# A change to a kernel

A Trainium2 kernel in raw Bass. Each change is traced through the code before it is run; then its result is given, and at the end why.

## The inputs

From the reference program:

~~~python
kernel_name = 'mk_xattn_ffn_d2_seqx_r4_22eaa5'
~~~

The reference program's inputs, by name, type and shape:

~~~text
x: float32 [4, 1024, 256]
ctx_1024: float32 [4, 77, 256]
mask_1x1xSxS2_fk1: float32 [1, 1, 1024, 77]
mask_Bx1xSxS2_bk1: bool [4, 1, 1024, 77]
L0_xattn_wq_w: float32 [256, 256]
L0_xattn_wq_b: float32 [256]
L0_xattn_wk_w: float32 [256, 256]
L0_xattn_wk_b: float32 [256]
L0_xattn_wv_w: float32 [256, 256]
L0_xattn_wv_b: float32 [256]
L0_xattn_wo_w: float32 [256, 256]
L0_xattn_wo_b: float32 [256]
L0_ffn_router: float32 [256, 8]
L0_ffn_experts_gate: float32 [8, 256, 128]
L0_ffn_experts_up: float32 [8, 256, 128]
L0_ffn_experts_down: float32 [8, 128, 256]
L0_ffn_shared_gate: float32 [256, 256]
L0_ffn_shared_up: float32 [256, 256]
L0_ffn_shared_down: float32 [256, 256]
L1_xattn_Wq: float32 [256, 256]
L1_xattn_bq: float32 [256]
L1_xattn_Wk: float32 [256, 256]
L1_xattn_bk: float32 [256]
L1_xattn_Wv: float32 [256, 256]
L1_xattn_bv: float32 [256]
L1_xattn_Wo: float32 [256, 256]
L1_xattn_bo: float32 [256]
L1_ffn_ln1_g: float32 [256]
L1_ffn_ln1_b: float32 [256]
L1_ffn_w1: float32 [1024, 256]
L1_ffn_b1: float32 [1024]
L1_ffn_ln2_g: float32 [1024]
L1_ffn_ln2_b: float32 [1024]
L1_ffn_w2: float32 [256, 1024]
L1_ffn_b2: float32 [256]
~~~

## The kernel

This version passes the check below. Parts that the changes do not touch are left out, as marked.

~~~python
from contextlib import ExitStack
import numpy as np
import concourse.bass as bass
from concourse import mybir
F32 = mybir.dt.float32
F32R = mybir.dt.float32r
BF16 = mybir.dt.bfloat16
U8 = mybir.dt.uint8
ALU = mybir.AluOpType
ACT = mybir.ActivationFunctionType
AX = mybir.AxisListType
P = 128
B, SQ, D = 4, 1024, 256
# ... lines 14 to 17 left out
T = B * SQ // P
# ... lines 19 to 56 left out
def count(eng, sem, n):
    if n > 0:
        eng.wait_ge(sem, n)
# ... lines 60 to 84 left out
def factors(dve, sb, tiles, v, y, n, s_y, s_f, to=("rs", "nm")):
# ... lines 86 to 126 left out
def diagonal(pool, sb, t, done):
    pool.tensor_scalar(sb["dg"][t % 2][:], sb["ident"][:], sb["sa"][:, 2, t:t + 1], 1.0, ALU.mult,
# ... lines 129 to 151 left out
def keys_phase(nc, dram, sb):
    with ExitStack() as ctx:
# ... lines 154 to 164 left out
        pst = lambda n, s: ctx.enter_context(nc.psum_tensor(n + sb["tag"], s, F32))
# ... lines 166 to 189 left out
        def _(pool):
# ... lines 191 to 193 left out
            pool.memset(sb["ident"][:], 0.0).then_inc(s_c, 1)
# ... lines 195 to 215 left out
            pool.affine_select(out=sb["ident"][:], in_=sb["ident"][:], compare_op=ALU.not_equal, fill=1.0,
# ... lines 217 to 230 left out
        def _(act):
# ... lines 232 to 239 left out
            for b in range(B):
# ... lines 241 to 243 left out
                act.activation(rep[b % 2][:, :, 0:HG * SK].rearrange("p g (a n) -> p g a n", n=SK),
                               c.broadcast_to([P, G, HG, SK]), ACT.Copy)
                act.activation(rep[b % 2][:, :, HG * SK:CK * P], sb["ctx"][:, :, 0:CK * P - HG * SK],
                               ACT.Copy).then_inc(s_rep, 1)
# ... lines 248 to 274 left out
            dve.wait_ge(sb["x_in"][0], 16)
            for t in range(TB):
                last = dve.bn_stats(st[:, t, :], sb["x"][:, t, :])
            last.then_inc(s_bn, 1)
            values(2)
            dve.wait_ge(s_bn, 1)
            for t in range(TB):
                last = dve.bn_aggr(sb["mv"][:, t, :], st[:, t, :])
            last.then_inc(s_bn, 1)
            dve.wait_ge(s_bn, 2)
            variance(dve, sb, first, vr[:], s_var)
            values(3)
            factors(dve, sb, first, vr[:], yr[:], 0, s_y, s_f)
        @block.tensor
        def _(pe):
            pe.wait_ge(s_bvb, 1)
            for k in range(G):
                mm = pe.matmul(po[:, 0:D], bvb[:, k, :], aw[:, k, 3 * D:4 * D], start=(k == 0), stop=(k == G - 1))
            mm.then_inc(s_bo, 1)
            for g in range(G):
                for k in range(G):
                    mm = pe.matmul(pk[:, g, 0:B * SK], aw[:, k, D + g * P:D + (g + 1) * P], sb["ctx"][:, k, :],
                                   start=(k == 0), stop=(k == G - 1))
                mm.then_inc(s_kt, 1)
            for b in range(B):
                pe.wait_ge(s_rep, b + 1)
                if b >= 2:
                    pe.wait_ge(s_vb, b - 1)
                for c in range(CK):
                    h = first_pair(c) * QH
                    for k in range(G):
                        wv = aw[:, k, 2 * D:3 * D].rearrange("p (g w) -> p g w", g=G)[:, :, h:h + P // 2]
                        mm = pe.matmul(pv[:, b % 2, c * P:(c + 1) * P], rep[b % 2][:, k, c * P:(c + 1) * P],
                                       wv, start=(k == 0), stop=(k == G - 1))
                mm.then_inc(s_v, 1)
def weight_piece(sb, low, n):
    if n < CH:
        return sb["W"][:, n, low * G * D:(low + 1) * G * D].rearrange("p (k d) -> p k d", d=D)
    c = 2 * (n - CH)
    return sb["W"][:, c:c + 2, 2 * G * D + low * D:2 * G * D + (low + 1) * D]
def raw_part(sb, n):
    return sb["rep"][n // 2][:, (n % 2) * PIECE:(n % 2 + 1) * PIECE].rearrange("p (k d) -> p k d", d=D)
def raw_piece(dram, n):
    if n < CH:
        return dram["gu"][:, n * D:(n + 1) * D].rearrange("(k p) d -> p k d", p=P)
    c = 2 * (n - CH)
    return dram["dn"][c * P:(c + 2) * P, :].rearrange("(c p) d -> p c d", p=P)
def attention_phase(nc, dram, sb, layer):
    tag = sb["tag"]
    spent, sb["spent"] = sb["spent"] if layer else [], [] if layer else sb["spent"]
    with ExitStack() as ctx:
        sem = lambda n: taken(ctx, nc, sb, n + tag)
        sbt = lambda n, s, d=F32: ctx.enter_context(nc.sbuf_tensor(n + tag, s, d))
        pst = lambda n, s, d=F32: ctx.enter_context(nc.psum_tensor(n + tag, s, d))
        (early_st, early_mv, factor_step, powers_ok, gathered, padded, logged, refined, normed, xt_ps, xt_sb, q_ps, q_sb, scored, masked, maxed, shifted, exped, pt_ps, pt_sb,
         weighed, recips, o_norm, projected, biased, added, stated) = (sem(n) for n in (
             "early_st", "early_mv", "factor_step", "powers_ok", "gathered", "padded", "logged", "refined", "normed", "xt_ps", "xt_sb", "q_ps", "q_sb", "scored", "masked", "maxed", "shifted",
             "exped", "pt_ps", "pt_sb", "weighed", "recips", "o_norm", "projected", "biased", "added", "stated"))
        if layer == 1:
            (x_normed, x_step, x_biased, rows_ok, x_max, x_unit, x_inverse, x_round, x_diag) = (sem(n) for n in (
                "x_normed", "x_step", "x_biased", "rows_ok", "x_max", "x_unit", "x_inverse", "x_round", "x_diag"))
            first_joined = sem("first_joined")
        NS = HG * SK
        QS = HQ * SK
        chunks = [(g, c) for g in range(G) for c in range(CK)]
        J = -(-len(chunks) // 4)
        pair = lambda n, s: [sbt(f"{n}{i}", s) for i in range(2)]
        turned = sb["sx"][1][:].rearrange("p j d -> p (j d)")
        xn, xt = ([turned[:, (2 * n + i) * D:(2 * n + i + 1) * D] for i in range(2)] for n in range(2))
        q, ot, rc = (pair(n, [P, D]) for n in ("q", "ot", "rc"))
        sm = pair("sm", [P, G, NS])
        mx = pair("mx", [P, G, HG])
        pr = pair("pr", [P, G, CK * P])
        if layer == 0:
            spare = sb["V1"][:].rearrange("p b g c w -> p (b g c w)").rearrange("p (u n w) -> p u n w", u=2, w=P)
            pt = [spare[:, i, :, :] for i in range(2)]
        else:
            pt = [buffer[:].rearrange("p (n w) -> p n w", w=P) for buffer in sb["rep"]]
        st = pair("st", [P, 6])
        pA = pst("pA", [P, 512])
# ... lines 355 to 360 stand in the diff
                "first_step", "abs_sums", "abs_total", "quant_step", "clipped", "y_in"))
            s_scaled = sem("scaled")
            rowsum, wsc, wabs = sbt("w_rowsum", [P, 4]), sbt("w_scale", [P, 2]), sbt("w_abs", [P, 2])
            halves = [slice(i * HID, (i + 1) * HID) for i in range(2)]
            yb = [sb["ha"][:, a * TB:(a + 1) * TB, :] for a in range(TOPK)]
            raw = [sb[n][:].rearrange("p k n -> p (k n)") for n in ("w1", "w2")]
            rounded = [sb[n][:].rearrange("p k n -> p (k n)") for n in ("q1", "q2")]
            ABS, TOTAL, ROWS = (4, 5, 6, 7), 8, (9, 10, 12, 13, 14, 15)
            SCALES, CLIPS, ROUNDS = (24, 25, 28, 29), (26, 27, 30, 31), (27, 28, 31, 32)
            UNITS, ROUND_X, JOINS = (24, 25, 26, 27), (28, 29), (-1, 1, 3, 5)
        block = ctx.enter_context(nc.Block())
        aw, bqkv, bo = sb["aw"][layer], sb["bqkv"][layer], sb["bo"][layer]
        X, K, V, sel, MV = sb["x"], sb["K"], sb["V"], sb["sel"], sb["mv"]
        batch = lambda b: slice(b * TB, (b + 1) * TB)
        four = lambda n: slice(n * ST, (n + 1) * ST)
        own_norm, mlp_norm = ("rs", "nm"), ("rs_x", "nm_x")
        if layer == 0:
            turns = [(batch(b), -1 if b == 1 else TB * (b - 1), own_norm) for b in range(1, B)]
        else:
            turns = [(slice(AHEAD, ST), -3, own_norm), (slice(ST, TB), -1, own_norm)]
            turns += [(four(n), ST * n - 5, own_norm) for n in range(TB // ST, T // ST)]
            turns += [(four(n), ST * n + 5, mlp_norm) for n in range(T // ST - 1)]
            turns.sort(key=lambda turn: turn[1])
        turned_by = lambda t, to: max([n + 1 for n, (of, _, what) in enumerate(turns) if what == to and of.start <= t],
                                      default=0)
        FIRST = turns[0][0].start
        def normed_at(t):
            return [t - TB - 2] if 0 <= t - TB - 2 < XT else []
        vr = [sbt(f"var{b}", [P, TB]) for b in range(len(turns))]
        powers = sbt("powers", [P, TB])
        early = sbt("early", [P, T, 6])
        def ahead(t):
            if layer == 0:
                n, many = (TB + 2 * (t + 4), 2) if t < 0 else (2 * TB + t, 1)
                return [n + i for i in range(many) if n + i < T]
            if t in (-3, -1):
                return list(range(AHEAD, ST) if t == -3 else range(ST, TB))
            return [TB + t] if 0 <= t < T - TB else []
        of_chunks = lambda j: range(4 * j, min(4 * j + 4, len(chunks)))
        rounds = [[(h + r, h) for h in range(PAIRS)] for r in range(2)]
        @block.sync
        def _(sp):
            if layer == 0:
                rows = lambda ap: ap.rearrange("(k p) n -> p k n", p=P)
                sp.dma_start(sb["rt"][:], rows(dram["rt"])).then_inc(sb["moe_in"], 16)
                sp.dma_start(sb["aw"][1][:], rows(dram["aw"][1])).then_inc(sb["att_in"][1], 16)
                sp.dma_start(sb["m1"][:], rows(dram["m1"])).then_inc(sb["att_in"][1], 16)
                sp.wait_ge(sb["zeros_ok"], 1)
                blocks = NE * REGION // GW // ZEROINGS
                for n in range(max(ZEROINGS, PIECES)):
                    if n < PIECES:
                        if n >= RAW:
                            sp.wait_ge(sb["split_low"], n - RAW + 1)
                        sp.dma_start(raw_part(sb, n % RAW), raw_piece(dram, n)).then_inc(sb["raw_in"][n % RAW], 16)
                    if n < ZEROINGS:
                        sp.wait_ge(added, n + 1)
                        sp.dma_start(dram["slots"][n * blocks * GW:(n + 1) * blocks * GW, :]
                                     .rearrange("(n p j) d -> p n (j d)", p=P, j=ST),
                                     sb["sx"][0][:].rearrange("p (a j) d -> p a (j d)", a=1).broadcast_to([P, blocks, ST * ROW])
                                     ).then_inc(sb["zeroed"], 16)
                sp.wait_ge(sb["zeroed"], 16 * ZEROINGS)
            else:
                rows = lambda ap: ap.rearrange("(k p) n -> p k n", p=P)
                for a in range(TOPK):
                    sp.dma_start(yb[a], mixed_rows(dram, a, TB, TB)).then_inc(y_in, 16)
                for name in ("w1", "w2"):
                    sp.dma_start(sb[name][:], rows(dram[name])).then_inc(sb["w_in"], 16)
                for name in MLP_ROWS:
                    sp.dma_start(sb[name][:], dram[name].broadcast_to(list(sb[name].shape))).then_inc(sb["mlp_in"], 16)
        @block.gpsimd
        def _(pool):
            clear_spent(pool, spent)
            for u in range(2):
                pool.memset(pr[u][:, :, NS:CK * P], 0.0).then_inc(padded, 1)
            pool.memset(powers[:], -0.5).then_inc(powers_ok, 1)
            def shift(t, u, g):
                pool.wait_ge(maxed, G * t + g + 1)
                heads = sm[u][:, g, :].rearrange("p (h k) -> p h k", k=SK)
                pool.tensor_tensor(heads, heads,
                                   mx[u][:, g, :].rearrange("p (h a) -> p h a", a=1).broadcast_to([P, HG, SK]),
# ... lines 441 to 465 left out
                if a == 0:
                    pool.wait_ge(sb["y_in"][2], 16 * TOPK)
                else:
                    pool.wait_ge(first_joined, ST - AHEAD + 1 + a)
                pool.tensor_tensor(of, of, sb["rep"][a][:, 0:ST * D], ALU.add).then_inc(first_joined, 1)
            def rows_of(t):
                if t == ROWS[0]:
                    pool.wait_ge(sb["mlp_in"], 16 * len(MLP_ROWS))
                    pool.wait_ge(s_q, 2)
                    pool.tensor_scalar(sb["clip"][:], sb["wsi"][:], 1e-5, None, ALU.mult).then_inc(rows_ok, 1)
                for n, name in enumerate(("g1", "c1")):
                    if t == ROWS[n]:
                        pool.tensor_scalar(sb[name][:], sb[name][:], sb["wsi"][:, 0:1], None, ALU.mult).then_inc(rows_ok, 1)
                for n in range(4):
                    if t == ROWS[2 + n]:
                        row = sb[("g2", "c2")[n // 2]][:, n % 2 * 512:(n % 2 + 1) * 512]
                        pool.tensor_scalar(row, row, sb["wsi"][:, 1:2], None, ALU.mult).then_inc(rows_ok, 1)
            def between(t):
                if t in JOINS:
                    join(JOINS.index(t), 0)
                rows_of(t)
                for n in normed_at(t - 1):
                    pool.wait_ge(x_normed, n + 1)
                    offset_x(pool, sb, n, x_biased)
                if t in ROUND_X:
                    pool.wait_ge(x_inverse, 1)
                    for n in range(2):
                        round_x(pool, sb, 2 * ROUND_X.index(t) + n, x_round)
            def behind(t):
                if t in JOINS:
                    join(JOINS.index(t), 1)
                for b, a, when in ((2, 0, 0), (2, 1, 2), (3, 0, 4), (3, 1, 6)):
                    if t == when:
                        fetch(pool, dram, sb, b, a)
                for n in normed_at(t - 1):
                    if n == 0:
                        pool.wait_ge(rows_ok, 3)
                    pool.wait_ge(x_normed, n + 1)
                    scale_x(pool, sb, n, x_step)
                    shift_x(pool, sb, n, 2 * n + 1, x_step)
                if t == T:
                    for n in range(READY):
                        diagonal(pool, sb, n, x_diag)
            def open_norms(t):
                for n, (of, turn, to) in enumerate(turns):
                    if t == turn:
                        if to == own_norm:
                            pool.wait_ge(early_mv, of.stop - FIRST)
                        else:
                            pool.wait_ge(gathered, of.stop)
                        open_norm(pool, sb, of, vr[n][:, 0:of.stop - of.start], factor_step, to)
            def close_norms(t):
                for n, (of, turn, to) in enumerate(turns):
                    if t == turn + 1:
                        if n == 0:
                            pool.wait_ge(powers_ok, 1)
                        wide = of.stop - of.start
                        close_norm(pool, sb, of, vr[n][:, 0:wide], powers[:, 0:wide], n, factor_step, to)
            def step(t, u, has):
                if has(1):
                    shift(t + 1, 1 - u, 0)
                close_norms(t)
                if layer == 1:
                    between(t)
                if has(1):
                    shift(t + 1, 1 - u, 1)
                    bias(t + 1)
                if layer == 1:
                    behind(t)
                if layer == 1 and t == -3:
                    second_pair()
                    second_half(0)
                if layer == 1 and t == -2:
                    second_half(1)
                if layer == 0 and 0 <= t - SPLIT_FROM < PIECES:
                    residue(t - SPLIT_FROM)
                open_norms(t)
            lay_out_steps(step, 3, 1)
        @block.tensor
        def _(pe):
# ... lines 546 to 554 stand in the diff
                count(pe, q_sb, t)
                for g in range(G):
                    for k in range(G):
                        mm = pe.matmul(pA[:, D + g * P:D + (g + 1) * P], aw[:, k, g * P:(g + 1) * P],
                                       xt[u][:, k * P:(k + 1) * P], start=(k == 0), stop=(k == G - 1),
                                       skip_group_check=True)
                mm.then_inc(q_ps, 1)
            def scores(t, u):
                pe.wait_ge(q_sb, t + 1)
                count(pe, masked, G * t)
                for g in range(G):
                    for r in range(ROWS_OF_HEADS):
                        own = slice(r * QH, (r + 1) * QH)
                        mm = pe.matmul(pS[:, r, g * QS:(g + 1) * QS], q[u][own, g * P:(g + 1) * P],
                                       K[own, t // TB, g, :], start=True, stop=True, skip_group_check=True)
                mm.then_inc(scored, 1)
            def turn_p(t, u, j):
                if j == 0:
                    if t == 0:
                        pe.wait_ge(padded, 2)
# ... lines 575 to 580 stand in the diff
                    mm = pe.transpose(pT[:, (J * t + j) % 2, (n % 4) * P:(n % 4 + 1) * P],
                                      pr[u][:, g, c * P:(c + 1) * P], sb["ident"][:])
                mm.then_inc(pt_ps, 1)
            def weigh(t, u):
                count(pe, added, t)
                for g in range(G):
                    pe.wait_ge(pt_sb, J * t + g + 2)
                    for r in range(2):
                        for what in range(2):
                            for c, h in rounds[r]:
                                own = slice(h * QH, (h + 1) * QH)
                                of = slice((h - first_pair(c)) * QH, (h - first_pair(c) + 1) * QH)
                                left = sel[:, c, of] if what else V[:, t // TB, g, c, of]
                                at = what * D + g * P
                                mm = pe.matmul(pO[own, at:at + P], left, pt[u][:, g * CK + c, :],
                                               start=(g == 0 and r == 0 and what == 0), stop=(r == 1),
                                               skip_group_check=True)
                mm.then_inc(weighed, 1)
            def project(t, u):
                pe.wait_ge(o_norm, t + 1)
                for k in range(G):
                    mm = pe.matmul(pO[:, 0:D], ot[u][:, k * P:(k + 1) * P], aw[:, k, 3 * D:4 * D],
                                   start=(k == 0), stop=(k == G - 1), skip_group_check=True)
                mm.then_inc(projected, 1)
            def total():
                pe.wait_ge(s_abs, len(ABS))
                pe.matmul(pA[:, 0:4], sb["ones"][:], rowsum[:], start=True, stop=True).then_inc(s_tot, 1)
                pe.wait_ge(s_q, 1)
            def step(t, u, has):
                if has(0):
                    turn_p(t, u, 0)
                    turn_p(t, u, 1)
                if has(2):
# ... lines 614 to 626 stand in the diff
                    weigh(t, u)
            lay_out_steps(step, 4, 1)
        @block.scalar
        def _(act):
            if layer == 0:
                act.preload_act_table_set("natural_log_exp_and_others")
            def norm(t, u):
                count(act, factor_step, 4 * turned_by(t, own_norm))
                count(act, xt_ps, t - 1)
                act.activation(xn[u], X[:, t, :], ACT.Identity, scale=sb["rs"][:, t:t + 1],
                               bias=sb["nm"][:, t:t + 1]).then_inc(normed, 1)
# ... lines 638 to 644 stand in the diff
                    count(act, pt_ps, J * (t - 1))
                act.activation(pr[u][:, g, 0:NS], sm[u][:, g, :], ACT.Exp).then_inc(exped, 1)
            def pt_out(t, u, j):
                if j == 0:
                    count(act, weighed, t - 1)
                act.wait_ge(pt_ps, J * t + j + 1)
                if layer == 1 and t == 0 and j == 0:
                    act.wait_ge(first_joined, ST - AHEAD + 1 + TOPK)
                lo, n = 4 * j, len(of_chunks(j))
                act.activation(pt[u][:, lo:lo + n, :].rearrange("p n t -> p (n t)"),
                               pT[:, (J * t + j) % 2, 0:n * P], ACT.Copy).then_inc(pt_sb, 1)
            def inverse(t, u):
                act.wait_ge(weighed, t + 1)
                act.activation(rc[u][:], pO[:, D:2 * D], ACT.Ln).then_inc(logged, 1)
                act.wait_ge(logged, t + 1)
                act.activation(rc[u][:], rc[u][:], ACT.Exp, scale=-1.0).then_inc(recips, 1)
            def round_weights(n):
                act.wait_ge(sb["raw_in"][n % RAW], 16 * (n // RAW + 1))
                act.activation(weight_piece(sb, 0, n), raw_part(sb, n % RAW), ACT.Copy).then_inc(sb["split_high"], 1)
            def step(t, u, has):
                if has(-1):
                    inverse(t - 1, 1 - u)
                if layer == 0 and 0 <= t - SPLIT_FROM < PIECES:
                    round_weights(t - SPLIT_FROM)
                if has(0):
                    pt_out(t, u, 0)
                    pt_out(t, u, 1)
                    pt_out(t, u, 2)
                if has(1):
                    exp(t + 1, 1 - u, 0)
                if has(3):
                    xt_out(t + 3, 1 - u)
                if has(1):
                    exp(t + 1, 1 - u, 1)
                if has(4):
                    norm(t + 4, u)
            def with_weights(t, u, has):
                step(t, u, has)
                if layer == 1:
                    for n in normed_at(t):
                        if n == 0:
                            act.wait_ge(joined, ST * TOPK)
                        act.wait_ge(factor_step, 4 * turned_by(n, mlp_norm))
                        norm_x(act, sb, n, x_normed)
                    if t in ABS:
                        n, half = ABS.index(t) // 2, halves[ABS.index(t) % 2]
                        act.wait_ge(sb["w_in"], 2 * 16)
                        act.activation(rounded[n][:, half], raw[n][:, half], ACT.Abs,
                                       accum_out=rowsum[:, ABS.index(t):ABS.index(t) + 1]).then_inc(s_abs, 1)
                    if t in ROUNDS:
                        n, half = ROUNDS.index(t) // 2, halves[ROUNDS.index(t) % 2]
                        act.wait_ge(s_clip, ROUNDS.index(t) + 1)
                        act.wait_ge(s_abs, len(ABS))
                        act.activation(rounded[n][:, half], raw[n][:, half], ACT.Copy, bias=-MAGIC)
            lay_out_steps(with_weights, 4, 1)
        @block.vector
        def _(dve):
            def mask(t, u, g):
                dve.wait_ge(scored, t + 1)
                count(dve, exped, G * (t - 2) + g + 1)
                if layer == 1 and t % TB == 0 and g == 0:
                    dve.wait_ge(s_m, 2 * (t // TB) + 2)
                every = sb["mask"][:, t if layer else t % TB, :].rearrange("p (a b k) -> p a b k", a=1, b=1)
                dve.tensor_tensor(sm[u][:, g, :].rearrange("p (b h k) -> p b h k", b=ROWS_OF_HEADS, k=SK),
                                  pS[:, :, g * QS:(g + 1) * QS].rearrange("p b (h k) -> p b h k", k=SK),
                                  every.broadcast_to([P, ROWS_OF_HEADS, HQ, SK]),
                                  ALU.min if layer else ALU.add).then_inc(masked, 1)
            def largest(t, u, g):
                dve.wait_ge(masked, G * t + g + 1)
                dve.tensor_reduce(mx[u][:, g, :], sm[u][:, g, :].rearrange("p (h k) -> p h k", k=SK),
                                  AX.X, ALU.max).then_inc(maxed, 1)
            def q_out(t, u):
                dve.wait_ge(q_ps, t + 1)
                count(dve, scored, t - 1)
                dve.tensor_tensor(q[u][:].rearrange("p (g n) -> p g n", g=G),
                                  pA[:, D:2 * D].rearrange("p (g n) -> p g n", g=G),
                                  bqkv[:, 0, :].rearrange("p (g a) -> p g a", a=1).broadcast_to([P, G, P]),
                                  ALU.add).then_inc(q_sb, 1)
            def refine(t, u):
                dve.wait_ge(recips, t + 1)
# ... lines 725 to 728 left out
            def normalise(t, u):
                count(dve, projected, t - 1)
# ... lines 731 to 763 left out
            def scales():
                dve.wait_ge(s_tot, 1)
                dve.tensor_reduce(wabs[:], pA[:, 0:4].rearrange("p (n h) -> p n h", h=2), AX.X, ALU.add).then_inc(s_q, 1)
# ... lines 767 to 828 left out
def moe_phase(nc, dram, sb):
    tag = sb["tag"]
    spent, sb["spent"] = sb["spent"], []
    with ExitStack() as ctx:
        sem = lambda n: taken(ctx, nc, sb, n + tag)
        sbt = lambda n, s, d=F32: ctx.enter_context(nc.sbuf_tensor(n + tag, s, d))
        pst = lambda n, s, d=F32: ctx.enter_context(nc.psum_tensor(n + tag, s, d))
# ... lines 836 to 960 left out
        def _(pe):
# ... lines 962 to 964 left out
            def turn(g, u, j, opening=False):
# ... lines 966 to 970 left out
                for k in range(G):
                    mm = pe.transpose(to[:, k * P:(k + 1) * P], rows[u][:, j, k * P:(k + 1) * P], sb["ident"][:])
# ... lines 973 to 979 left out
            def route_back(g):
                pe.wait_ge(l_sb, g + 1)
                for j in range(ST):
                    mm = pe.transpose(pL[:, j * P:(j + 1) * P], lg[:, j * P:(j + 1) * P], sb["ident"][:])
# ... lines 984 to 1054 left out
            def quad_turn(q, h, u):
                pe.wait_ge(loaded[u], 16 * (h + 1))
                pe.wait_ge(q_low, 2 * q + 1)
                for k in range(G):
                    for j in range(ST):
                        mm = pe.transpose(bX[k][:, j * P:(j + 1) * P], sx[u][:, j, k * P:(k + 1) * P], sb["ident"][:])
# ... lines 1061 to 1116 left out
        def _(act):
# ... lines 1118 to 1125 left out
            def x_high(g, u, j, opening=False):
                act.wait_ge(xt_ps, ST * g + j + 1)
                of = first_bank[j] if opening else pX[:, 0:D]
                act.activation(xh[u][:, :, j * P:(j + 1) * P], of.rearrange("p (k n) -> p k n", k=G),
                               ACT.Copy).then_inc(xh_ok, 1)
            def logits_out(g):
                act.wait_ge(l_ps, g + 1)
                act.activation(lg[:], pL[:], ACT.Copy).then_inc(l_sb, 1)
            def replicate(b):
                c = sb["ctx"][:, :, b * SK:(b + 1) * SK].rearrange("p g (a n) -> p g a n", a=1)
                act.activation(copies[b].rearrange("p g (a n) -> p g a n", n=SK), c.broadcast_to([P, G, TURNS, SK]),
                               ACT.Copy).then_inc(s_rep, 1)
# ... lines 1138 to 1144 left out
            def high(s, c):
# ... lines 1146 to 1148 left out
                act.activation(hh[c][:], hf[c][:], ACT.Copy).then_inc(hh_ok, 1)
# ... lines 1150 to 1180 left out
            def quad_high(q, u, k):
                act.wait_ge(q_turned, 2 * q + k + 1)
                act.activation(xh[u][:, k, :], bX[k][:], ACT.Copy).then_inc(q_high, 1)
            weights_at = {}
            def gate_up_weights(q, u):
                at = weights_at[q] = act.value_load(tab_w[0:1, q:q + 1], min_val=0, max_val=(NE - 1) * WC)
                act.wait_ge(q_gated, q + 1)
                act.activation(wb[u][:, 0:2 * G * D], flat_w[:, bass.ds(at, 2 * G * D)], ACT.Copy).then_inc(q_wg, 1)
            def down_weights(q, u):
                at = weights_at.pop(q)
                act.wait_ge(q_down, q + 1)
                act.activation(wb[u][:, 2 * G * D:WC], flat_w[:, bass.ds(at + 2 * G * D, 2 * D)], ACT.Copy).then_inc(q_wd, 1)
# ... lines 1193 to 1195 left out
            def quad_hh(q, u):
                act.wait_ge(q_mixed, q + 3)
                act.wait_ge(q_down, q + 1)
                act.activation(hh[u][:], hf[u][:], ACT.Copy).then_inc(q_hh, 1)
# ... lines 1200 to 1452 left out
def mlp_phase(nc, dram, sb):
    with ExitStack() as ctx:
        sem = lambda n: ctx.enter_context(nc.semaphore(n + "_m"))
        sbt = lambda n, s, d=F32: ctx.enter_context(nc.sbuf_tensor(n + "_m", s, d))
        pst = lambda n, s, d=F32: ctx.enter_context(nc.psum_tensor(n + "_m", s, d))
# ... lines 1458 to 1478 left out
        pA = pst("pA", [P, 2, D])
# ... lines 1480 to 1532 left out
        def _(pe):
            def turn_x(p):
                count(pe, qx_ok, 2 * p + 2 - QUAD)
                count(pe, qat_sb, p)
                for n in range(2):
                    for k in range(G):
                        mm = pe.transpose(pA[:, n, k * P:(k + 1) * P], ha[:, 2 * p + n, k * P:(k + 1) * P], sb["ident"][:])
                mm.then_inc(qat_ps, 1)
            def offset(t, u):
                count(pe, diag_ok, t + 1 - READY)
                count(pe, gelu_ok, t - 1)
# ... lines 1544 to 1554 left out
            def turn_h(t, u):
                pe.wait_ge(qh_ok, t + 1)
                count(pe, qct_sb, t)
                for k in range(KH):
                    mm = pe.transpose(pC[:, k * P:(k + 1) * P], hn[u][:, k * P:(k + 1) * P], sb["ident"][:])
                mm.then_inc(qct_ps, 1)
            def down(t, u):
                pe.wait_ge(qct_sb, t + 1)
                count(pe, y_ok, t)
# ... lines 1564 to 1566 left out
            def step(t, u, has):
# ... lines 1568 to 1571 left out
                if has(5):
                    if (t + 5) % 2 == 0:
                        turn_x((t + 5) // 2)
# ... lines 1575 to 1579 left out
        def _(act):
            act.preload_act_table_set("gelu_and_others")
            def x_turned(p):
                act.wait_ge(qat_ps, p + 1)
                count(act, up_ps, 2 * (p - 1))
                act.activation(qat[p % 2][:].rearrange("p n k q -> p (n k q)"), pA[:].rearrange("p n d -> p (n d)"),
                               ACT.Copy, bias=-MAGIC).then_inc(qat_sb, 1)
            def h_rounded(t, u):
                act.wait_ge(hs_ok, t + 1)
                act.activation(hn[u][:], hn[u][:], ACT.Copy, bias=MAGIC, scale=col(sc[u], 2)).then_inc(qh_ok, 1)
            def squares(t, u):
                act.wait_ge(mean_ok, t + 1)
                count(act, squared, t)
                act.activation(sq[:], ge[u][:], ACT.Square, bias=col(se[u], 1),
                               accum_out=col(se[u], 2)).then_inc(squared, 1)
            def h_turned(t, u):
                act.wait_ge(qct_ps, t + 1)
                count(act, down_ps, t - 1)
                act.activation(qct[u][:].rearrange("p k n -> p (k n)"), pC[:], ACT.Copy, bias=-MAGIC).then_inc(qct_sb, 1)
            def gelu(t, u):
                act.wait_ge(up_ps, t + 1)
                count(act, squared, t - 1)
                count(act, centred, t - 1)
# ... lines 1603 to 1622 left out
        def _(dve):
# ... lines 1624 to 1626 left out
            def centre(t, u):
                dve.wait_ge(mean_ok, t + 1)
                count(dve, qct_ps, t - 1)
# ... lines 1630 to 1654 left out
            def units(t):
# ... lines 1656 to 1658 left out
                if phase < 2:
                    first = q * QUAD + 2 * phase
                    count(dve, x_step, 2 * (first + 2 - XT))
# ... lines 1662 to 1683 left out
def build(nc, dram):
    with ExitStack() as ctx:
        sb = {"spent": []}
# ... lines 1687 to 1694 left out
        keep("ident", [P, P])
# ... lines 1696 to 1796 left out
~~~

## The check

Each version is built for the chip and then run in the instruction-level simulator with its race detector on. The run must end, and the outputs must be finite and agree with the reference within bounds. A version can fail by a data race, a semaphore race, a deadlock, NaN or inf, wrong values, a read of memory that it has not written, or a refusal by the build. The simulator fills memory that was never written with NaN and refuses most reads of bytes that still belong to an earlier tile.

## Change 1, to the kernel above

~~~diff
--- before.py
+++ after.py
@@ -355,6 +355,7 @@
         pO = pst("pO", [P, 512])
         pS = pst("pS", [P, 4, 512])
         pT = pst("pT", [P, 2, 512])
+        spare_half = lambda t: pT[:, (J * (t - 3) + J - 1) % 2, D:2 * D]
         joined = sem("joined")
         if layer == 1:
             s_m, s_abs, s_tot, s_q, s_clip, y_in = (sem(n) for n in (
@@ -546,9 +547,8 @@
             def turn_x(t, u):
                 pe.wait_ge(normed, t + 1)
                 count(pe, xt_sb, t)
-                count(pe, q_sb, t)
                 for k in range(G):
-                    mm = pe.transpose(pA[:, k * P:(k + 1) * P], xn[u][:, k * P:(k + 1) * P], sb["ident"][:])
+                    mm = pe.transpose(spare_half(t)[:, k * P:(k + 1) * P], xn[u][:, k * P:(k + 1) * P], sb["ident"][:])
                 mm.then_inc(xt_ps, 1)
             def queries(t, u):
                 pe.wait_ge(xt_sb, t + 1)
@@ -575,6 +575,7 @@
                     pe.wait_ge(exped, G * t + 1)
                 if j == 1:
                     pe.wait_ge(exped, G * t + 2)
+                    pe.wait_ge(xt_sb, min(t + 3, T))
                 count(pe, pt_sb, J * t + j - 1)
                 for n in of_chunks(j):
                     g, c = chunks[n]
@@ -614,13 +615,13 @@
                     queries(t + 2, u)
                 if has(0):
                     turn_p(t, u, 2)
+                if has(3):
+                    turn_x(t + 3, 1 - u)
                 if has(-1):
                     project(t - 1, 1 - u)
                 if layer == 1 and t == TOTAL:
                     pe.wait_ge(q_sb, t + 3)
                     total()
-                if has(3):
-                    turn_x(t + 3, 1 - u)
                 if has(2):
                     scores(t + 2, u)
                 if has(0):
@@ -638,7 +639,7 @@
             def xt_out(t, u):
                 act.wait_ge(xt_ps, t + 1)
                 count(act, q_ps, t - 1)
-                act.activation(xt[u], pA[:, 0:D], ACT.Copy).then_inc(xt_sb, 1)
+                act.activation(xt[u], spare_half(t), ACT.Copy).then_inc(xt_sb, 1)
             def exp(t, u, g):
                 act.wait_ge(shifted, G * t + g + 1)
                 if g == 0:
~~~

### Trace

1. Hunks.
- Hunk 1 defines `spare_half(t)`: columns D:2D (256:512) of bank `(J*(t-3)+J-1)%2` of `pT`, whose two [P,512] fp32 halves are one bank each.
- Hunk 2: `turn_x` loses `count(pe, q_sb, t)` and transposes into `spare_half(t)` instead of `pA[:, 0:D]`.
- Hunk 3: `turn_p` with j == 1 also waits `xt_sb >= min(t+3, T)`.
- Hunk 4: `turn_x(t+3)` moves to directly behind `turn_p(t, u, 2)`, ahead of `project` and `total`.
- Hunk 5: `xt_out` reads `spare_half(t)`.

2. Constants. T = 32. The steps call j = 0, 1, 2, so J = 3. `pO[own, what*D + g*P]` over D = 256 gives G = 2, so `len(chunks)` = 2·CK lies in 9..12, which makes it 10 or 12. CK is defined in lines left out.

3. Does round j = 2 fill the whole bank? It writes columns `(n % 4)*P` for n in `range(8, len(chunks))`: 0:256 for CK = 5, 0:512 for CK = 6. The line `pe.wait_ge(pt_sb, J*t + g + 2)` in `weigh` lets g = 0 start after two copies (chunks 0..7) and fits both values. In `keys_phase`, `pv[:, b % 2, c*P:(c+1)*P]` has matmuls 128 wide, which also fixes nothing. With CK = 6, `turn_x` would overwrite chunks 10 and 11 before `pt_out` copies them. The printed lines do not settle CK, so the trace continues with the case of 10 chunks.

4. Bank in step t. `turn_x(t+3)` uses bank (3t+2)%2, the same bank as `turn_p(t, u, 2)`. Step 0 uses bank 0 for j0, bank 1 for j1, bank 0 for j2 and x(3). Step 1 uses banks 1, 0, 1 and 1. The prologue x(0), x(1), x(2) gives −7%2 = 1, −4%2 = 0, −1%2 = 1.

5. The earlier content of columns 256:512. `turn_p(t, 0)` filled that bank fully. `turn_p(t, 2)` waits `count(pe, pt_sb, J*t + 1)`, which is the completion of `pt_out(t, 0)`, and `turn_x` follows it on PE. That read is finished before the new write.

6. Is xt(t+3) overwritten before `xt_out` reads it? The next writer of that bank is `turn_p(t+1, 1)`, bank (3t+4)%2. It waits `xt_sb >= min(t+4, 32)`, the completion of `xt_out(t+3)`. At t = 0 the wait is 3 and covers x(2) in bank 1. `turn_p(0, 0)` writes bank 0, last used by x(1); `turn_x(2)` earlier waited `xt_sb >= 2`. At the end the wait stops at 32, which `xt_out(31)` reaches.

7. Deadlock? `xt_out(t+2)` sits in ACT step t−1 behind `exp(t, ·, 0)` and needs `xt_ps >= t+3` and `q_ps >= t+1`, both from earlier PE steps. `turn_x(t+3)` needs `normed >= t+4` from `norm(t+3)`, the last instruction of ACT step t−1, which needs nothing from PE step t. No cycle forms.

8. Removed wait. `count(pe, q_sb, t)` kept `turn_x` out of bank `pA` while `q_out` read `pA[:, D:2*D]`. `turn_x` no longer touches `pA`, `queries` keeps its own `count(pe, q_sb, t)`, and `total` keeps `q_sb >= t+3` and `s_q >= 1`. Nothing is lost there.

9. Can ScalarE read the bank while `turn_x` writes it? PE step 0 runs `turn_p(0, u, 2)`, whose last transpose carries `then_inc(pt_ps, 1)` and brings `pt_ps` to 3. The next PE instructions are `turn_x(3)`, with waits `normed >= 4` and `xt_sb >= 3`. Both were met in ACT step −1, and the second was already waited for in `turn_p(0, 1)`. So the G transposes into bank 0, columns 256:512, can start at once. On ACT, `pt_out(0, u, 2)` waits only `pt_ps >= 3` and reads `pT[:, 0, 0:n*P]` on all 128 partitions. Ordering would come, for example, from `pt_sb >= 3` before `turn_x(3)`, or `xt_ps >= 4` before `pt_out(0, 2)`. PE has seen `pt_sb >= 1` only, and ACT waits `xt_ps >= 4` later, in `xt_out(3)`. The two accesses are unordered, and the same pair recurs in every step up to t = 28.

10. Do disjoint columns save it? The Trainium skill, "PSUM — Partial Sum Buffer", states that two engines on one bank and quadrant collide even at disjoint columns, and that the guard must be by bank and quadrant rather than by address. The removed `q_sb` wait was this kind of guard for `pA`, and the new bank has none. With CK = 6 the same pair overlaps in bytes, which is also a race.

11. Operands. An fp32 transpose into 128 columns inside one bank and a ScalarE read of PSUM are legal. No space is added.

12. Weighing. Steps 5 to 8 close. Step 9 leaves a TensorE write and a ScalarE read on one `pT` bank with no ordering on any schedule, first at step 0 of layer 0. Wrong values could only follow from it. The forecast is a reported PSUM bank conflict between `turn_x(3)` and `pt_out(0, u, 2)`.

Verdict before the run: it fails with a data race (chance of passing: 10 in 100).

### Result

The version failed with a data race.

~~~text
PsumBankConflict: PSUM bank conflict (core 0): Activation READ(pT_a0) and the earlier PE WRITE(pT_a0) both use PSUM bank 6, partitions 0-31, and nothing orders them: the earlier instruction is PE instruction #92 and engine Activation is only synchronized with PE instructions through #90.
Prior Instruction I-625 :  PE Matmult out=[dt.float32@pT_a0_set+384:[[1024, 128], [1, 128]]] in=[dt.float32@ident_set:[[128, 128], [1, 128]], dt.float32@sx1_set+384:[[1088, 128], [1, 128]]] start_tensor_calc=True stop_tensor_calc=True is_transpose=True tile_size=(128, 128) tile_position=(0, 0)  update:S[xt_ps_a0]++1
Current Instruction I-2948 : ACT Activation wait:S[pt_ps_a0]>=3 out=[dt.float32@V1_set+1024:[[2560, 128], [1, 256]]] in=[dt.float32@pT_a0_set:[[1024, 128], [1, 256]], 0, 1, 0] func=ActivationFunctionType.Copy  update:S[pt_sb_a0]++1
~~~

## Trying a fix

Step 9 found it: PE #92 is the second transpose of `turn_x(3)` (`pT`+384), moved by hunk 4; Activation's `pt_ps>=3` reaches only #90. The 256-column read means 10 chunks. Making `pt_out` wait for `xt_ps` orders the pair without stalling PE ahead of `project`.

~~~diff
--- before.py
+++ after.py
@@ -650,4 +650,6 @@
                     count(act, weighed, t - 1)
                 act.wait_ge(pt_ps, J * t + j + 1)
+                if j == J - 1:
+                    act.wait_ge(xt_ps, min(t + 4, T))
                 if layer == 1 and t == 0 and j == 0:
                     act.wait_ge(first_joined, ST - AHEAD + 1 + TOPK)
~~~

The last copy of each step now follows `turn_x(t+3)`, whose columns 256:512 miss the copied 0:256. That transpose needs only `normed >= t+4` and `xt_sb >= t+3`, both from ACT step t-1, so no cycle forms; `min` ends the wait at 32. The next PE writer, `turn_p(t+1, 1)`, already waits for this copy through `pt_sb` and for `xt_out(t+3)` through `xt_sb`. A fault in left-out lines remains the chief risk. Chance of passing: 91 in 100.

The patched version passed the check.

The run confirms that ordering the pair ends the report; the patched version was not run on a chip. The patch cures the fault and keeps every hunk, giving up only an overlap that one bank cannot allow. The forecast's "last copy of each step" fits t ≤ 28: in steps 29 to 31 `turn_x(t+3)` does not exist, and `xt_ps >= 32` is already met. No other printed place needs mending.

## Why change 1 failed

The deciding rule, in the message and in the Trainium skill, "PSUM — Partial Sum Buffer", is that two engines on one bank and quadrant need ordering whatever the address. That page gives error 1004 and wrong reads when such accesses overlap in time, so the fault could show on a chip too (not run). In the original kernel that bank's next writer, `turn_p(t+1, ·, 1)`, waited `pt_sb >= 3t+3`.

The trace in hindsight. Step 9 decided it, and its second remedy, `xt_ps >= 4` before `pt_out(0, 2)`, is what the patched version supplies for every step up to t = 28; step 10 gave the bank rule. Step 7 calls `norm(t+3)` "the last instruction of ACT step t−1": in layer 1 `with_weights` issues `norm_x` and the `ABS` and `ROUNDS` activations after it in some steps. The finding of no cycle is unaffected. The doubt in step 3 is settled: round 2 has two chunks, ten in all, so CK = 5 and no bytes overlap. The patched version relies on that, since its copy follows the new write. Steps 2 and 3 rested on left-out definitions of G and CK, and the step ranges in steps 4, 6 and 9 on the unprinted `lay_out_steps`.

To carry over. When one engine's output moves into unused columns of a PSUM bank, and another engine accesses the same quadrants of that bank, check that each such access and the new write are ordered: the later one must wait, directly or through other engines, on an increment that comes with the earlier one's completion or after it.
